# A change to a kernel

A Trainium2 kernel in raw Bass. Each change is traced through the code before it is run; then its result is given, and at the end why.

## The inputs

From the reference program:

~~~python
kernel_name = 'mk_lm_tower_d1_tok_ids768_r4_3e7bb3'
~~~

The reference program's inputs, by name, type and shape:

~~~text
x: int32 [64, 128]
fside_BSS_adj_cooc: float32 [64, 128, 128]
itok_BS_1_30519: int32 [64, 128]
fside_BSS_adj_het: float32 [64, 128, 128]
itok_BS_0_30521: int32 [64, 128]
fside_BSS_adj_isg: float32 [64, 128, 128]
itok_BS_1_30520: int32 [64, 128]
L0_tok_word_emb: float32 [30522, 192]
L0_tok_pos_emb: float32 [128, 192]
L0_tok_W_cooc: float32 [16, 192]
L0_tok_b_cooc: float32 [16]
L0_tok_W_het: float32 [16, 192]
L0_tok_b_het: float32 [16]
L0_tok_W_isg: float32 [16, 192]
L0_tok_b_isg: float32 [16]
L0_tok_W_proj: float32 [192, 240]
L0_tok_b_proj: float32 [192]
L0_tok_ln_gamma: float32 [192]
L0_tok_ln_beta: float32 [192]
L0_attn_w1: float32 [16, 3]
L0_attn_b1: float32 [16]
L0_attn_w2: float32 [16, 16]
L0_attn_b2: float32 [16]
L0_attn_w3: float32 [192, 16]
L0_attn_b3: float32 [192]
L0_attn_freq: float32 [16]
L0_attn_deltas_abs: float32 [192]
L0_attn_bias: float32 [192]
L0_ffn_Wr: float32 [8, 192]
L0_ffn_Wi: float32 [8, 768, 192]
L0_ffn_bi: float32 [8, 768]
L0_ffn_Wo: float32 [8, 192, 768]
L0_ffn_bo: float32 [8, 192]
~~~

## The kernel

This version passes the check below. Parts that the changes do not touch are left out, as marked.

~~~python
from contextlib import ExitStack
import concourse.bass as bass
from concourse import mybir
B, S, D = 64, 128, 192
V = 30522
GRAPHS, GD = 3, 16
E, F = 8, 768
D0 = 128
D1 = D - D0
PG = D1 + GRAPHS * GD
Q = 4
NQ = B // Q
FC = F // 128
WI, WO = 2 * F, FC * D
WE = WI + WO
UP, DOWN = WI + FC, WO + D
BLOB = UP + DOWN
XROW = 2 * D + 4
TS = 256
NT = (2 * B * S + E * (TS - 1)) // TS
NC = NT * TS // 128
CC = 8
NCH = D // CC
RING = 4
KG = GRAPHS * Q
QG = 4
GRP = QG * Q
NG = NQ // QG
XR = D // D1
HC = D // 2
PIECES = ((0, 8), (8, 24), (32, 32))
GROUPS = ((0, 32), (32, 32))
HALF = B // 2
RXN = 4
W3 = 3
WB = 2
ROUNDS = -(-NT // WB)
AHEAD = 3
RX = 4
TG = 16
TB = B // TG
PICKS = 2 * TB
ID_0 = float((127 + 7 - B) * S)
NFFT = 2 * S
EPS_TOK, EPS_LN = 1e-12, 1e-5
TWO_PI = 6.283185307179586
# ... lines 47 to 49 left out
MAGIC = 12582912.0
SPARE = TS
def tower(nc, t, out):
    fp32, bf16, i32, u32 = mybir.dt.float32, mybir.dt.bfloat16, mybir.dt.int32, mybir.dt.uint32
    ALU, ACT, AX = mybir.AluOpType, mybir.ActivationFunctionType, mybir.AxisListType
    ctx = ExitStack()
    with ctx:
        def sb(name, shape, dt=fp32):
            return ctx.enter_context(nc.sbuf_tensor(name, shape, dt))
        def sem(name):
            return ctx.enter_context(nc.semaphore(name))
        def repeat(ap, at, n):
            dims = [list(d) for d in ap.ap]
            dims.insert(at, [0, n])
            return bass.AP(tensor=ap.tensor, offset=ap.offset, ap=dims)
        def reverse(ap):
            dims = [list(d) for d in ap.ap]
            step, n = dims[-1]
            dims[-1] = [-step, n]
            return bass.AP(tensor=ap.tensor, offset=ap.offset + step * (n - 1), ap=dims)
        def after(eng, semaphore, value):
            if not isinstance(value, int) or value > 0:
                eng.wait_ge(semaphore, value)
        def steps(eng, n, body, first=1, last=0):
            for it in range(first):
                body(it)
            with eng.Fori(first, n - last) as it:
                body(it)
            for it in range(n - last, n):
                body(it)
        out_rows = out[0:B * S, :].rearrange("(b s) d -> b s d", s=S)
        kpad_d = nc.dram_tensor("kpad_d", (D, NFFT), fp32).ap()
        xtab_d = nc.dram_tensor("xtab_d", (B * S, XROW // 2), fp32).ap()
        blob_d = nc.dram_tensor("blob_d", (E, 128, BLOB), fp32).ap()
        def parts(room):
            up_w, down_w = room[:, 0:UP], room[:, UP:BLOB]
            return (up_w[:, 0:WI // 2].bitcast(bf16), up_w[:, WI // 2:WI].bitcast(bf16), up_w[:, WI:UP],
                    down_w[:, 0:WO // 2].bitcast(bf16), down_w[:, WO // 2:WO].bitcast(bf16), down_w[:, WO:DOWN])
        ident = sb("ident", [128, 128])
        identb = sb("identb", [128, 128], bf16)
        tri = sb("tri", [128, 128], bf16)
        ones_b = sb("ones_b", [128, 128], bf16)
        zero_f = sb("zero_f", [128, 2, D])
        iota_f = sb("iota_f", [128, 256])
        iota_r = sb("iota_r", [128, NC, 2], bf16)
# ... lines 95 to 97 left out
        cs = sb("cs", [128, 2, KG])
        ids_i = sb("ids_i", [128, 1 + GRAPHS, B], i32)
        wp0 = sb("wp0", [128, D])
        wp1 = sb("wp1", [PG, D])
# ... lines 102 to 109 left out
        filt = sb("filt", [128, 2, 4])
        net = sb("net", [16, 16 + D + 3 + 16 + S])
        w2T, w3T, net_cols = net[:, 0:16], net[:, 16:16 + D], net[:, 16 + D:19 + D]
        w1T, net_z = net[0:3, 19 + D:35 + D], net[0:3, 35 + D:35 + D + S]
        kT = sb("kT", [128, 2, NFFT])
        emb_g = sb("emb_g", [128, 2, Q, D])
        ev_g = sb("ev_g", [128, 2, GRAPHS, Q, D])
        adj_s = sb("adj_s", [128, 2, GRAPHS, Q, 128])
        gt_s = sb("gt_s", [128, 2, KG])
        xt0 = sb("xt0", [128, 2, Q * 128])
        xt1 = sb("xt1", [128, 2, Q * 128])
        ys = sb("ys", [128, 2, Q, D])
        stats = sb("stats", [128, GRP, 6])
        mv = sb("mv", [128, GRP, 2])
        rs = sb("rs", [128, 3, HALF])
        ln1 = sb("ln1", [128, Q])
        ln2 = sb("ln2", [128, 2, 2, Q])
        ln3 = sb("ln3", [128, 2, B])
        Hs = sb("Hs", [128, B, D])
        start = Hs[:, B - 8:B, :].rearrange("p b d -> p (b d)")
        share_w = Hs[:, B - 9, 0:128]
        pos, bproj = start[:, 0:D], start[:, D:2 * D]
        posT0, posT1 = start[:, 2 * D:2 * D + 128], start[0:D1, 2 * D + 128:2 * D + 256]
        dec = start[:, 2 * D + 256:2 * D + 512].rearrange("p (c t) -> p c t", c=2)
        sinb = start[0:16, 2 * D + 512:2 * D + 1152].rearrange("p (n t) -> p n t", n=5)
        U_room = sb("U", [128, max(D * B, B * XROW // 2)])
        U = U_room[:, 0:D * B]
        Ut = U.rearrange("p (c b) -> p c b", b=B)
        wst = sb("wst", [128, WE])
        blob = sb("blob", [128, BLOB])
        xrow_f = U_room[:, 0:B * XROW // 2].rearrange("p (b x) -> p b x", b=B)
# ... lines 141 to 154 left out
        def carve(n):
            at[0] += n
            assert at[0] <= 2 * GRAPHS * Q * D
            return rt[:, at[0] - n:at[0]]
        xn = carve(2 * Q * D).rearrange("p (a q d) -> p a q d", a=2, q=Q)
        def xn_of(i):
            return xn[:, i % RXN, :, :] if i % RXN < 2 else emb_g[:, i % RXN - 2, :, :]
        oh = carve(2 * E * B).rearrange("p (k b e) -> p k b e", k=2, e=E)
        sl = carve(E * B).rearrange("p (b e) -> p b e", e=E)
        ohb = sb("ohb", [128, E * B], bf16)
        cum = sb("cum", [128, E * B], bf16)
        def of_group(room, g):
            first, n = GROUPS[g]
            return room[:, E * first:E * (first + n)].rearrange("p (e b) -> p e b", e=E)
        cnt = carve(4 * E).rearrange("p (a e) -> p a e", a=4)
        slot = carve(2 * B)
        sloti = carve(3 * 2 * B).bitcast(i32).rearrange("p (a k b) -> p a k b", a=3, k=2)
        slq = sb("slq", [128, TG, 2, TB], bf16)
        slp = sb("slp", [128, TG, 2, TB], bf16)
        cnti = sb("cnti", [128, 2, E], i32)
        row_k = sb("row_k", [128, NC])
        row_o = carve(NC)
        id_f = carve(NC)
        id_g = sb("id_g", [128, NC], i32)
        id_s = sb("id_s", [128, NC], i32)
        eidr = carve(1)
        eid = sb("eid", [1, NT], i32)
        tp = old_adj[:, 0:2 * CC * 128].rearrange("p (a c t) -> p a c t", a=2, c=CC)
        seg = wst[:, 1600:1600 + E * HALF].rearrange("p (e b) -> p e b", e=E)
# ... lines 184 to 186 left out
        def sums(i):
            return bank[5 + i // 2][:, (i % 2) * NC:(i % 2 + 1) * NC]
# ... lines 189 to 191 left out
        def carve_h(n):
            at_h[0] += n
            assert at_h[0] <= D * B
            return flat[:, at_h[0] - n:at_h[0]]
# ... lines 196 to 203 left out
        bank = [ctx.enter_context(nc.psum_tensor(f"bank{i}", [128, 512], fp32)) for i in range(8)]
# ... lines 205 to 218 left out
        ev_in = [[sem(f"ev_in{p}{j}") for j in range(GRAPHS)] for p in range(2)]
        pool_turn = sem("pool_turn")
        sp_turn = sem("sp_turn")
        summed = sem("summed")
        colsum = sem("colsum")
        cs_ready = sem("cs_ready")
        emb_t = sem("emb_t")
        xt_ready = sem("xt_ready")
        gvec = sem("gvec")
        gt_ready = sem("gt_ready")
        gfeat = sem("gfeat")
        gfeat_ready = sem("gfeat_ready")
        proj = sem("proj")
        proj_read = sem("proj_read")
        ln_ready = sem("ln_ready")
        rows_done = sem("rows_done")
        moments_done = sem("moments_done")
        w_in = sem("w_in")
        w_hi = sem("w_hi")
        w_lo = sem("w_lo")
        w_out = sem("w_out")
        toep_in = [sem(f"toep_in{s}") for s in range(RING)]
        turned = sem("turned")
        conv = sem("conv")
        conv_read = sem("conv_read")
        rest_done = sem("rest_done")
        ln_done = sem("ln_done")
        hi_done = sem("hi_done")
        lo_done = sem("lo_done")
        xrow_out = sem("xrow_out")
        h_out = sem("h_out")
# ... lines 250 to 284 left out
        N_LOADS = 17
        def store_expert(eng, e):
            eng.wait_ge(w_lo, e + 1)
            eng.dma_start(blob_d[bass.ds(e, 1), :, :].rearrange("e p x -> p (e x)"), blob[:, :]).then_inc(w_out, 16)
        @block.sync
        def _(sp):
            n = [0]
            def load(dst, src):
                n[0] += 1
                sp.dma_start(dst, src).then_inc(loaded, 16)
# ... lines 295 to 316 left out
            def load_adj(i, p):
                for j in range(GRAPHS):
                    sp.dma_start(adj_s[:, p, j, :, :].rearrange("p r h -> p (r h)"),
                                 t["adj"][j][bass.ds(i * Q, Q), :, :].rearrange("b (c r) h -> (b c) (r h)", r=Q)).then_inc(adj_in[p], 16)
            def load_expert(e):
                sp.dma_start(wst[:, :], t["wsrc"][bass.ds(e, 1), :, :].rearrange("e p x -> p (e x)")).then_inc(w_in, 16)
                bi, bo = parts(blob)[2], parts(blob)[5]
                sp.dma_start(bi, t["bi"][bass.ds(e, 1), :, :].rearrange("e p x -> p (e x)")).then_inc(w_in, 16)
                sp.dma_start(bo,
                              t["bo"][bass.ds(e, 1), :, :].rearrange("e o x -> o (e x)").to_broadcast([128, D])).then_inc(w_in, 16)
            load_adj(0, 0)
            load_adj(1, 1)
            load_expert(0)
            with sp.Fori(0, NQ // 2 - 1) as it:
                for p in range(2):
                    sp.wait_ge(colsum, 2 * it + p + 1)
# ... lines 333 to 340 left out
            def load_toep(c, s):
                src = bass.AP(tensor=kpad_d.tensor, offset=c * (CC * NFFT), ap=[[1, 128], [NFFT, CC], [1, 128]])
                sp.dma_start(toep[:, s, :, :], src).then_inc(toep_in[s], 16)
            sp.wait_ge(gvec, NQ)
            for s in range(RING):
                load_toep(s, s)
# ... lines 347 to 351 left out
            def store_rows(g):
                sp.dma_start(out_rows[bass.ds(g * GRP, GRP), :, :].rearrange("b s d -> s b d"),
                             Hs[:, bass.ds(g * GRP, GRP), :]).then_inc(h_out, 16)
            def store_inputs(g):
                sp.wait_ge(wts_done, g // 2 + 1)
                sp.sem_inc(sp_turn, 1)
                sp.wait_ge(lo_done, QG * (g + 1))
                sp.sem_inc(sp_turn, 1)
                sp.dma_start(xtab_d[bass.ds(g * (GRP * S), GRP * S), :].rearrange("(b s) x -> s b x", s=S),
                             xrow_f[:, bass.ds(g * GRP, GRP), :]).then_inc(xrow_out, 16)
            sp.wait_ge(cast_done, 1)
            sp.dma_start(out[B * S:B * S + SPARE, :].rearrange("(a p) d -> p a d", a=2),
                         zero_f[:, :, :]).then_inc(h_out, 16)
            sp.wait_ge(conv_read, NCH)
            for g in range(NG):
# ... lines 367 to 372 left out
            def expert(q):
                return sp.value_load(eid[0:1, bass.ds(q, 1)], min_val=0, max_val=E - 1)
            def load_up(e, w):
                sp.dma_start(wbuf[w][:, 0:UP], blob_d[bass.ds(e, 1), :, 0:UP].rearrange("e p x -> p (e x)")).then_inc(wi_in[w], 16)
            def load_down(e, w):
                sp.dma_start(wbuf[w][:, UP:BLOB], blob_d[bass.ds(e, 1), :, UP:BLOB].rearrange("e p x -> p (e x)")).then_inc(wo_in[w], 16)
# ... lines 379 to 406 left out
        def _(pool):
            def gathers(i):
# ... lines 409 to 412 left out
                for b in range(Q):
                    pool.indirect_dma_start(emb_g[:, p, b, :], None, t["word_emb"],
                                            bass.IndirectOffsetOnAxis(ap=ids_i[:, 0, i * Q + b:i * Q + b + 1], axis=0)).then_inc(emb_in[p], 16)
                after(pool, gvec, i - 1)
                for j in range(GRAPHS):
                    landed = emb_in[p] if j < 2 else ev_in[p][0]
                    if j > 0:
                        pool.wait_ge(landed, 16 * Q * (i // 2 + 1))
                    for b in range(Q):
                        pool.indirect_dma_start(ev_g[:, p, j, b, :], None, t["word_emb"],
                                                bass.IndirectOffsetOnAxis(ap=ids_i[:, 1 + j, i * Q + b:i * Q + b + 1], axis=0)).then_inc(ev_in[p][j], 16)
            pool.wait_ge(ids_in, 16)
            for i in range(NQ):
                gathers(i)
            for c in range(D0 // CC, NCH):
# ... lines 428 to 430 left out
            def low(i):
                b = bass.ds(i * Q, Q)
                if i == 0:
                    pool.wait_ge(conv, NCH)
                turned_by = max(0, min(NQ, -(-((i + 1) * Q * XROW // 2 - 72 * B) // (Q * D1))))
                after(pool, xn_t, turned_by)
                rows, hi, lo = xn_of(i), xrow[:, b, 0:D], xrow[:, b, D:2 * D]
                pool.wait_ge(ln_done, i + 1)
                nc.gpsimd.tensor_copy(hi, rows).then_inc(hi_done, 1)
                pool.wait_ge(hi_done, i + 1)
                nc.gpsimd.tensor_tensor(lo[:, :, 0:D1], rows[:, :, D0:D], hi[:, :, D0:D], ALU.subtract)
                nc.gpsimd.tensor_tensor(lo[:, :, D1:D], rows[:, :, 0:D0], hi[:, :, 0:D0], ALU.subtract).then_inc(lo_done, 1)
            for i in range(NQ):
                low(i)
            def fetch(q):
                after(pool, hid, q - RX + 1)
                for h in range(2):
                    pool.indirect_dma_start(xg_f[:, q % RX, h, :], None, xtab_d,
                                            bass.IndirectOffsetOnAxis(ap=id_g[:, 2 * q + h:2 * q + h + 1], axis=0)).then_inc(xg_in[q % RX], 16)
            def add_rows(q):
                for h in range(2):
                    after(pool, scat[h], 16 * q)
                pool.wait_ge(yo_ready, q + 1)
                for h in range(2):
                    pool.indirect_dma_start(out, bass.IndirectOffsetOnAxis(ap=id_s[:, 2 * q + h:2 * q + h + 1], axis=0), yo[:, q % RX, h, :], None,
                                            compute_op=ALU.add).then_inc(scat[h], 16)
            pool.wait_ge(xrow_out, 16 * NG)
# ... lines 458 to 470 left out
        def _(pe):
            mm = nc.tensor.matmul
            pe.wait_ge(loaded, 16 * N_LOADS)
            mm(bank[7][0:16, 0:128], w1T, net_z, start=True, stop=True).then_inc(filt_step, 1)
            nc.tensor.transpose(bank[1][:, 0:128], pos[:, 0:D0], cst[:, 0:128])
            nc.tensor.transpose(bank[1][0:D1, 128:256], pos[:, D0:D], cst[:, 0:128]).then_inc(pos_t, 1)
            pe.wait_ge(pos_ts, 1)
            mm(bank[2][:, 0:D], posT0[:, :], wp0[:, :], start=True, stop=False)
            mm(bank[2][:, 0:D], posT1[:, :], wp1[0:D1, :], start=False, stop=True).then_inc(pos_t, 1)
            pe.wait_ge(cast_done, 1)
            for r in range(XR):
# ... lines 482 to 484 left out
            def filter_layer(n):
                pe.wait_ge(filt_in, n)
                if n == 1:
                    mm(bank[7][0:16, 128:256], w2T, sinb[:, 3, :], start=True, stop=True).then_inc(filt_step, 1)
                else:
                    mm(bank[7][:, 256:384], w3T[:, 0:D0], sinb[:, 4, :], start=True, stop=True)
                    mm(bank[7][0:D1, 384:512], w3T[:, D0:D], sinb[:, 4, :], start=True, stop=True).then_inc(filt_step, 1)
                    pe.wait_ge(kready, 2)
            def column_means(i, p):
                pe.wait_ge(summed, i + 1)
                after(pe, cs_ready, i)
                for j in range(GRAPHS):
                    k = p * KG + j * Q
                    last = mm(bank[0][:, k:k + Q], adj_s[:, p, j, 0, :], mean_w[:, :], start=True, stop=True)
                last.then_inc(colsum, 1)
            def turn_embeddings(it, i, p):
                after(pe, xt_ready, i)
                pe.wait_ge(emb_in[p], 16 * Q * (it + 1))
                for b in range(Q):
                    nc.tensor.transpose(bank[1][:, b * 128:(b + 1) * 128], emb_g[:, p, b, 0:D0], ident[:, :])
                    last = nc.tensor.transpose(bank[2][0:D1, b * 128:(b + 1) * 128], emb_g[:, p, b, D0:D], ident[:, :])
                last.then_inc(emb_t, 1)
            def graph_vectors(it, i, p):
                pe.wait_ge(cs_ready, i + 1)
                after(pe, gfeat_ready, i)
                for j in range(GRAPHS):
                    pe.wait_ge(ev_in[p][j], 16 * Q * (it + 1))
                    for b in range(Q):
                        k = j * Q + b
                        mm(bank[3][:, k:k + 1], ev_g[:, p, j, b, 0:D0], cs[:, p, k:k + 1], start=True, stop=True)
                        last = mm(bank[3][:, 16 + k:17 + k], ev_g[:, p, j, b, D - 128:D], cs[:, p, k:k + 1], start=True, stop=True)
                last.then_inc(gvec, 1)
            def graph_features(i):
                pe.wait_ge(gt_ready, i + 1)
                for j in range(GRAPHS):
                    for c in range(2):
                        last = mm(bank[3][:, 256:256 + Q], wg[:, c, j, :], gt_s[:, c, j * Q:(j + 1) * Q],
                                  start=j == 0 and c == 0, stop=j == GRAPHS - 1 and c == 1)
                last.then_inc(gfeat, 1)
            def project(i, p):
                after(pe, proj_read, i - 1)
                pe.wait_ge(gfeat_ready, i + 1)
                for b in range(Q):
                    ps = bank[4 + 2 * p + b // 2][:, (b % 2) * D:(b % 2 + 1) * D]
                    mm(ps, xt0[:, p, b * 128:(b + 1) * 128], wp0[:, :], start=True, stop=False)
                    last = mm(ps, xt1[0:PG, p, b * 128:(b + 1) * 128], wp1[:, :], start=False, stop=True)
                last.then_inc(proj, 1)
            def pair(it):
                for p in range(2):
                    i = 2 * it + p
                    opening = isinstance(it, int) and it == 0
                    turn_embeddings(it, i, p)
                    if not (isinstance(i, int) and i == NQ - 1):
                        column_means(i + 1, 1 - p)
                    graph_vectors(it, i, p)
                    graph_features(i)
                    if opening and p == 1:
                        filter_layer(2)
                    project(i, p)
                    if opening and p == 0:
                        filter_layer(1)
            column_means(0, 0)
            steps(pe, NQ // 2, pair, last=1)
            pe.wait_ge(rows_done, NQ)
            def chunk(it, s):
                c = it * RING + s
                pe.wait_ge(turned, c + 1)
                for k in range(CC):
                    n = 2 if k < CC - 1 else 1
                    last = mm(bank[6 + s % 2][:, k * B:(k + n) * B], tp[:, s % 2, k, :],
                              Ut[:, bass.ds(c * CC + k, n), :].rearrange("p c b -> p (c b)"), start=True, stop=True)
                last.then_inc(conv, 1)
            for s in range(RING):
                if s >= 2:
                    pe.wait_ge(conv_read, s - 1)
                chunk(0, s)
            with pe.Fori(1, NCH // RING) as it:
                for s in range(RING):
                    pe.wait_ge(conv_read, it * RING + s - 1)
                    chunk(it, s)
            def turn_quad(i):
                if i == 0:
                    pe.wait_ge(conv_read, NCH)
                after(pe, xnT_ready, i - 1)
                to = (bank[1], bank[2]) if i % 2 == 0 else (bank[5], bank[6])
                for h in range(Q // 2):
                    b = i * Q + 2 * h
                    if i == 0 and h == 0:
                        pe.wait_ge(rest_done, NCH - D0 // CC)
                    for c, part in enumerate((Hs[:, b, 0:D0], Hs[:, b + 1, 0:D0], rest_h[:, b:b + 2, :].rearrange("p b d -> p (b d)"))):
# ... lines 575 to 577 left out
            def score(i):
                p = i % 2
                g = next(k for k, (first, n) in enumerate(GROUPS) if i * Q < first + n)
                pe.wait_ge(xnT_ready, i + 1)
                after(pe, chosen, g - 1)
                for h in range(Q // 2):
                    at_h = (i * Q - GROUPS[g][0] + 2 * h) * E
                    for r in range(XR):
                        last = mm(bank[3 + g % 2][:, at_h:at_h + 128], xnT[:, p, XR * h + r, :], wr[:, r, :], start=r == 0, stop=r == XR - 1)
                last.then_inc(logits, 1)
            def rank(g):
                pe.wait_ge(hot_ready, g + 1)
                first, n = GROUPS[g]
                place = bank[7][:, E * first:E * (first + n)]
                by_row = lambda ap: ap.rearrange("p e b -> p b e")
                mm(place, tri[:, :], by_row(of_group(ohb, g)), start=True, stop=False)
                last = mm(place, ones_b[:, :], by_row(of_group(cum, g)), start=False, stop=g == 0)
                for k in range(g):
                    ends = of_group(cum, k)[:, :, GROUPS[k][1] - 1]
                    last = mm(place, ones_b[:, :], repeat(ends, 1, n), start=False, stop=k == g - 1)
                last = mm(bank[0][:, 0:E], ones_b[:, :], of_group(cum, g)[:, :, n - 1], start=g == 0, stop=g == len(GROUPS) - 1)
                last.then_inc(ranks, 1)
            pe.wait_ge(router_ready, 1)
            turn_quad(0)
            for i in range(NQ):
                if i + 1 < NQ:
                    turn_quad(i + 1)
                score(i)
            for g in range(len(GROUPS)):
                rank(g)
            pe.wait_ge(experts_at, 1)
            nc.tensor.transpose(bank[1][0:1, 0:128], eidr, ident[:, :]).then_inc(eid_turned, 1)
            zero_b = zero_f[:, 0, 0:64].bitcast(bf16)
            ramp = iota_r[:, :, :].rearrange("p n i -> p (n i)")[:, 0:2 * NC]
            for x in (5, 6):
                mm(bank[x][:, 0:2 * NC], zero_b, ramp, start=True, stop=False)
            for g in range(TG):
                pe.wait_ge(hot_p_ready, g + 1)
                pe.wait_ge(hot_s_ready, g + 1)
                for i in range(PICKS):
                    last = mm(sums(i % TB), hot_p[:, g % 2, i // 2, :, i % 2], hot_s[:, g % 2, i // 2, :, i % 2], start=False, stop=False)
                last.then_inc(pick_used, 1)
            for x in (5, 6):
                last = mm(bank[x][:, 0:2 * NC], zero_b, ramp, start=False, stop=True)
            last.then_inc(table, 1)
            pe.wait_ge(ids_done, 1)
            xT_ps = bank[0][:, :].bitcast(bf16)
            def turn_rows(q):
                pe.wait_ge(xg_in[q % RX], 32 * (q // RX + 1))
                for h in range(2):
                    for c in range(3):
                        last = nc.tensor.transpose(xT_ps[:, c * TS + h * 128:c * TS + h * 128 + 128],
                                                   xg[:, q % RX, h, c * 128:(c + 1) * 128], identb[:, :])
                last.then_inc(xg_t, 1)
            def up_tile(q):
# ... lines 633 to 637 left out
                for f in range(FC):
                    if f % 2 == 0:
                        after(pe, gelu, FC // 2 * (q - 1) + f // 2 + 1)
                    ps = bank[2 + f // 2][:, (f % 2) * TS:(f % 2 + 1) * TS]
                    a = slice(f * 128, (f + 1) * 128)
                    r = slice(F + f * 128, F + (f + 1) * 128)
                    mm(ps, hi[:, a], x0, start=True, stop=False)
                    mm(ps, hi[:, a], x2, start=False, stop=False)
                    mm(ps, lo[:, a], x0, start=False, stop=False)
                    mm(ps, hi[:, r], x1, start=False, stop=False)
                    last = mm(ps, lo[:, r], x1, start=False, stop=True)
                    if f % 2:
                        last.then_inc(up, 1)
            def down_tile(q):
# ... lines 652 to 654 left out
                pe.wait_ge(hid, q + 1)
                after(pe, biased, q - W3 + 1)
                for h in range(2):
                    ps = bank[5 + w][:, h * D:(h + 1) * D]
# ... lines 659 to 674 left out
        def _(act):
            f = nc.scalar.activation
            act.wait_ge(pos_t, 1)
            f(posT0[:, :], bank[1][:, 0:128], ACT.Copy)
            f(posT1[:, :], bank[1][0:D1, 128:256], ACT.Copy).then_inc(pos_ts, 1)
            def filter_sine(n):
                act.wait_ge(filt_arg, n + 1)
                f(sinb[:, 3 + n, :], sinb[:, 2, :], ACT.Sin).then_inc(filt_in, 1)
            def filter_decay():
                trow = cst[:, 512:640]
                f(dec[:, 0, :], trow, ACT.Exp, scale=filt[:, 0, 3:4])
                f(dec[0:D1, 1, :], trow[0:D1, :], ACT.Exp, scale=filt[0:D1, 1, 3:4]).then_inc(dec_done, 1)
            filter_sine(0)
            act.wait_ge(cast_done, 1)
            act.wait_ge(loaded, 16 * N_LOADS)
            def column_copy(i, p):
                act.wait_ge(colsum, i + 1)
                after(act, gvec, i - 1)
                f(cs[:, p, :], bank[0][:, p * KG:(p + 1) * KG], ACT.Copy).then_inc(cs_ready, 1)
            def embedding_copy(i, p):
                act.wait_ge(emb_t, i + 1)
                after(act, proj, i - 1)
                f(xt0[:, p, :], bank[1][:, :], ACT.Copy)
                f(xt1[0:D1, p, :], bank[2][0:D1, :], ACT.Copy).then_inc(xt_ready, 1)
            def graphs(i, p):
                act.wait_ge(gvec, i + 1)
                f(gt_s[:, 0, :], bank[3][:, 0:KG], ACT.Copy)
                f(gt_s[:, 1, :], bank[3][:, 16:16 + KG], ACT.Copy).then_inc(gt_ready, 1)
                act.wait_ge(gfeat, i + 1)
                f(xt1[D1:PG, p, :].rearrange("p (b s) -> p b s", b=Q), repeat(bank[3][D1:PG, 256:256 + Q], 2, 128), ACT.Relu,
                  bias=gbias[D1:PG, :]).then_inc(gfeat_ready, 1)
            def normal(i, p):
                act.wait_ge(ln_ready, i + 1)
                for b in range(Q):
                    last = f(Ut[:, :, bass.ds(i * Q + b, 1)].rearrange("p c b -> p (c b)"),
                             Hs[:, bass.ds(i * Q + b, 1), :].rearrange("p b d -> p (b d)"), ACT.Identity,
                             scale=ln2[:, p, 0, b:b + 1], bias=ln2[:, p, 1, b:b + 1])
                last.then_inc(rows_done, 1)
            def split_hi(e):
                act.wait_ge(w_in, 48 * (e + 1))
                f(parts(blob)[0], wst[:, 0:WI], ACT.Copy)
                f(parts(blob)[3], wst[:, WI:WE], ACT.Copy).then_inc(w_hi, 1)
            def pairs(it):
                for p in range(2):
                    i = 2 * it + p
                    embedding_copy(i, p)
                    if not (isinstance(i, int) and i == NQ - 1):
                        column_copy(i + 1, 1 - p)
                    graphs(i, p)
                    if isinstance(i, int) and i == 0:
                        filter_decay()
                        filter_sine(1)
                    if p:
                        split_hi(it)
                    if not (isinstance(i, int) and i == 0):
                        normal(i - 1, 1 - p)
                if not (isinstance(it, int) and it > 0):
                    store_expert(act, it)
            column_copy(0, 0)
            steps(act, NQ // 2, pairs, last=1)
            def turn(it, s):
                act.wait_ge(toep_in[s], 16 * (it + 1))
                after(act, conv, it * RING + s - 1)
                f(tp[:, s % 2, :, :], reverse(toep[:, s, :, :]), ACT.Copy).then_inc(turned, 1)
            turn(0, 0)
            turn(0, 1)
            normal(NQ - 1, 1)
            for s in range(2, RING):
                turn(0, s)
            with act.Fori(1, NCH // RING) as it:
                for s in range(RING):
                    turn(it, s)
            def seeds(k):
                first, n = PIECES[k]
                b = slice(first, first + n)
                act.wait_ge(var_ready, k + 1)
                f(seed[:, 1, b], seed[:, 0, b], ACT.Sqrt, scale=-2.0).then_inc(seed_ready, 1)
            def row_part(b):
                i = b // Q
                if b % Q == 0:
                    act.wait_ge(moments_done, next(k for k, (first, n) in enumerate(PIECES) if b < first + n) + 1)
                    after(act, lo_done, i - RXN + 1)
                last = f(xn_of(i)[:, b % Q, :], Hs[:, b, :], ACT.Identity, scale=ln3[:, 0, b:b + 1], bias=ln3[:, 1, b:b + 1])
                if b % Q == Q - 1:
                    last.then_inc(ln_done, 1)
            def turned_parts(i):
                p = i % 2
                src = (bank[1], bank[2]) if p == 0 else (bank[5], bank[6])
                act.wait_ge(xn_t, i + 1)
                after(act, logits, i - 1)
                f(xnT[:, p, 0:4, :], src[0][:, :].rearrange("p (c n) -> p c n", c=4), ACT.Copy)
                f(xnT[:, p, 4:6, :], src[1][:, 0:256].rearrange("p (c n) -> p c n", c=2), ACT.Copy).then_inc(xnT_ready, 1)
            def gap_exp(h):
                act.wait_ge(gap_ready, h + 1)
                b = slice(h * HALF, (h + 1) * HALF)
                f(wsm[:, 1, b], wsm[:, 0, b], ACT.Exp).then_inc(exp_done, 1)
            f(junk[:, :], mean_w[:, 0:1], ACT.Sqrt)
            done = 0
            for i in range(NQ):
                turned_parts(i)
                if i in (0, 5, 12):
                    seeds((0, 5, 12).index(i))
                if i == NQ - 1:
                    gap_exp(0)
                while done < min(3 * (i - 1), 8 + 3 * max(0, i - 6)):
# ... lines 780 to 786 left out
            for g in range(TG):
                act.wait_ge(hot_q_ready, g + 1)
                after(act, pick_used, g - 1)
                for k in range(2):
                    m = slice(k * TB // 2, (k + 1) * TB // 2)
                    last = f(hot_s[:, g % 2, m, :, :], hot_q[:, g % 2, m, :, :], ACT.Copy, scale=powers[:, k, g:g + 1])
                last.then_inc(hot_s_ready, 1)
            act.wait_ge(h_out, 16 * (NG + 1))
            def hidden(q, w):
                bi = parts(wbuf[q % WB])[2]
                for c in range(0, FC, 2):
                    act.wait_ge(up, FC // 2 * q + c // 2 + 1)
                    for d in (c, c + 1):
                        ps = bank[2 + c // 2][:, (d % 2) * TS:(d % 2 + 1) * TS]
                        f(hh[w][:, d, :], ps, ACT.Gelu, bias=bi[:, d:d + 1])
                        last = f(hf[w][:, d, :], ps, ACT.Gelu, bias=bi[:, d:d + 1])
                    last.then_inc(gelu, 1)
            for q in range(NT):
                after(act, down, q - W3 + 1)
                hidden(q, q % W3)
        @block.vector
        def _(dve):
# ... lines 809 to 811 left out
            v.tensor_copy(ident[:, :], cst[:, 0:128])
            v.tensor_copy(identb[:, :], cst[:, 0:128])
            v.tensor_scalar(tri[:, :], cst[:, 128:256], -1.0, None, ALU.add)
            v.tensor_copy(iota_f[:, :], cst[:, 256:512])
            v.tensor_copy(iota_r[:, :, :], repeat(cst[:, 256:256 + NC], 2, 2))
            v.memset(ones_b[:, :], 1.0)
            v.memset(zero_f[:, :, :], 0.0)
            v.memset(mean_w[:, :], 0.0)
            for h in range(2):
# ... lines 821 to 824 left out
            v.memset(onesf[:, :], 1.0)
            v.tensor_scalar(rev_e[:, :], cst[:, 256:256 + E], -1.0, float(E), ALU.mult, ALU.add)
            fence()
            for b in range(Q):
# ... lines 829 to 831 left out
            for j in range(GRAPHS):
                for c, first in ((0, 0), (1, 128 - D1)):
                    v.memset(wg[first:128, c, j, 0:D1 + j * GD], 0.0)
                    v.memset(wg[first:128, c, j, D1 + (j + 1) * GD:128], 0.0)
            v.tensor_scalar(filt[:, 0, 3:4], filt[:, 0, 0:1], -1.0, None, ALU.mult)
            v.tensor_scalar(filt[0:D1, 1, 3:4], filt[0:D1, 1, 0:1], -1.0, None, ALU.mult).then_inc(cast_done, 1)
            def filter_argument(n):
                dve.wait_ge(filt_step, n + 1)
                fence()
                v.tensor_scalar(sinb[:, 0, :], bank[7][0:16, n * 128:(n + 1) * 128], net_cols[:, n:n + 1], net_cols[:, 2:3], ALU.add, ALU.mult)
                fence()
                v.tensor_scalar(sinb[:, 1, :], sinb[:, 0, :], 1.0 / TWO_PI, MAGIC, ALU.mult, ALU.add)
                fence()
                v.tensor_scalar(sinb[:, 1, :], sinb[:, 1, :], MAGIC, None, ALU.subtract)
                src = sinb[:, 0, :]
                if n:
                    dve.wait_ge(filt_in, n)
                for c in (C1, C2, C3):
                    fence()
                    v.scalar_tensor_tensor(sinb[:, 2, :], sinb[:, 1, :], -c, src, ALU.mult, ALU.add)
                    src = sinb[:, 2, :]
                fence()
                v.tensor_scalar(sinb[:, 2, :], sinb[:, 2, :], 3.1415925, -3.1415925, ALU.min, ALU.max).then_inc(filt_arg, 1)
            def filter_taps():
                dve.wait_ge(filt_step, 3)
                dve.wait_ge(dec_done, 1)
                for c, n in ((0, D0), (1, D1)):
                    kk = kT[0:n, c, 0:S]
                    v.tensor_scalar(kk, bank[7][0:n, 256 + 128 * c:384 + 128 * c], filt[0:n, c, 1:2], 1.0 / NFFT, ALU.add, ALU.mult)
                    fence()
                    v.tensor_tensor(kk, kk, dec[0:n, c, :], ALU.mult)
                    fence()
                    v.tensor_tensor(kT[0:n, c, S - 1:S], kT[0:n, c, S - 1:S], filt[0:n, c, 2:3], ALU.add).then_inc(kready, 1)
            dve.wait_ge(pos_t, 2)
            v.tensor_tensor(posb[:, :], bank[2][:, 0:D], bproj[:, :], ALU.add).then_inc(pos_done, 1)
            dve.wait_ge(router_mean, 1)
            for h in range(2):
                e = slice(h * E, (h + 1) * E)
                half = slice(h * D1, (h + 1) * D1)
                v.tensor_tensor(wr[:, h, e], wr[:, h, e], bank[5][:, e], ALU.subtract)
                last = v.tensor_tensor(wr[half, 2, e], wr[half, 2, e], bank[5][half, e], ALU.subtract)
            last.then_inc(router_ready, 1)
            def rsqrt(n, out_ap, eps):
                y, t, x = rs[:, 0, 0:n], rs[:, 1, 0:n], rs[:, 2, 0:n]
                v.tensor_scalar(x, mv[:, 0:n, 1], eps, None, ALU.add)
                fence()
                v.tensor_scalar(y.bitcast(i32), x.bitcast(i32), 1, None, ALU.logical_shift_right)
                v.tensor_scalar(x, x, -0.5, None, ALU.mult)
                fence()
                v.tensor_scalar(y.bitcast(i32), y.bitcast(i32), -1.0, float(0x5F3759DF), ALU.mult, ALU.add)
                for step in range(3):
                    fence()
                    v.tensor_tensor(t, y, y, ALU.mult)
                    fence()
                    v.tensor_tensor(t, t, x, ALU.mult)
                    fence()
                    v.scalar_tensor_tensor(out_ap if step == 2 else y, t, 1.5, y, ALU.add, ALU.mult)
                fence()
            def aggregate(n):
                fence()
                for b in range(n):
                    v.bn_aggr(mv[:, b, :], stats[:, b, :])
                fence()
            def moments(n, src):
                for b in range(n):
                    v.bn_stats(stats[:, b, :], src(b))
                aggregate(n)
            def rows(i, p):
                dve.wait_ge(proj, i + 1)
                for h in range(Q // 2):
                    last = v.tensor_tensor(ys[:, p, 2 * h:2 * h + 2, :], bank[4 + 2 * p + h][:, 0:2 * D].rearrange("p (b d) -> p b d", b=2),
                                           repeat(posb[:, :], 1, 2), ALU.add)
                last.then_inc(proj_read, 1)
                fence()
                moments(Q, lambda b: ys[:, p, b, :])
                rsqrt(Q, ln1[:, :], EPS_TOK)
                h = lambda b: Hs[:, bass.ds(i * Q + b, 1), :].rearrange("p b d -> p (b d)")
                for b in range(Q):
                    v.scalar_tensor_tensor(ys[:, p, b, :], ys[:, p, b, :], mv[:, b, 0:1], gamma[:, :], ALU.subtract, ALU.mult)
                fence()
                for b in range(Q):
                    v.scalar_tensor_tensor(h(b), ys[:, p, b, :], ln1[:, b:b + 1], beta[:, :], ALU.mult, ALU.add)
                fence()
                moments(Q, h)
                after(dve, rows_done, i - 1)
                rsqrt(Q, ln2[:, p, 0, :], EPS_LN)
                v.scalar_tensor_tensor(ln2[:, p, 1, :], mv[:, 0:Q, 0], -1.0, ln2[:, p, 0, :], ALU.mult, ALU.mult).then_inc(ln_ready, 1)
                fence()
            def split_lo(e):
                dve.wait_ge(w_hi, e + 1)
                hi_up, lo_up, _, hi_down, lo_down, _ = parts(blob)
                v.tensor_tensor(lo_up, wst[:, 0:WI], hi_up, ALU.subtract)
                v.tensor_tensor(lo_down, wst[:, WI:WE], hi_down, ALU.subtract).then_inc(w_lo, 1)
            def row_sums(i, p, turn):
                dve.wait_ge(adj_in[p], 16 * GRAPHS * turn)
                a = adj_s[:, p, :, :, :]
                v.tensor_tensor(a[:, :, 0:2, :], a[:, :, 0:2, :], a[:, :, 2:4, :], ALU.add)
                fence()
                v.tensor_tensor(a[:, :, 0, :], a[:, :, 0, :], a[:, :, 1, :], ALU.add).then_inc(summed, 1)
            row_sums(0, 0, 1)
            row_sums(1, 1, 1)
            filter_argument(0)
            def pairs(it):
                if not (isinstance(it, int) and it == NQ // 2 - 1):
                    row_sums(2 * it + 2, 0, it + 2)
                rows(2 * it, 0)
                if isinstance(it, int) and it == 0:
                    filter_argument(1)
                    filter_taps()
                if not (isinstance(it, int) and it > 0):
                    split_lo(it)
                if not (isinstance(it, int) and it == NQ // 2 - 1):
                    row_sums(2 * it + 3, 1, it + 2)
                rows(2 * it + 1, 1)
            steps(dve, NQ // 2, pairs, last=1)
            split_lo(E - 1)
            fence()
            v.memset(seg[:, :, :], 1.0)
            fence()
            v.memset(seg[:, :, 0:1], 0.0)
            def add_conv(it, s):
                c = it * RING + s
                dve.wait_ge(conv, c + 1)
                h = Hs[:, :, bass.ds(c * CC, CC)]
                v.tensor_tensor(h, h, bank[6 + s % 2][:, :].rearrange("p (c b) -> p b c", b=B), ALU.add).then_inc(conv_read, 1)
            fence()
            def block_stats(r, places):
                for b in places:
                    v.bn_stats(hstats[:, b, r, :], Hs[:, b:b + 1, r * D1:(r + 1) * D1].rearrange("p b d -> p (b d)"))
# ... lines 961 to 973 left out
            def variances(k):
                first, n = PIECES[k]
                block_stats(2, range(first, first + n))
                fence()
                for b in range(first, first + n):
                    v.bn_aggr(hmv[:, b, :], hstats[:, b, :, :])
                fence()
                b = slice(first, first + n)
                v.tensor_scalar(seed[:, 0, b], hmv[:, b, 1], EPS_LN, -0.5, ALU.add, ALU.mult).then_inc(var_ready, 1)
            def scales(k):
                first, n = PIECES[k]
                b = slice(first, first + n)
                dve.wait_ge(seed_ready, k + 1)
                t = rs[:, 0, 0:n]
                v.reciprocal(seed[:, 2, b], seed[:, 1, b])
                fence()
                v.tensor_tensor(t, seed[:, 2, b], seed[:, 2, b], ALU.mult)
# ... lines 991 to 1019 left out
            def hot_sum(g):
                first, n = GROUPS[g]
                b = slice(first, first + n)
                flat_e = lambda ap: ap.rearrange("p e b -> p (e b)")
                v.tensor_tensor(of_group(ohb, g).rearrange("p e b -> p b e"), oh[:, 0, b, :], oh[:, 1, b, :], ALU.add)
                fence()
                v.tensor_tensor_scan(flat_e(of_group(cum, g)), flat_e(seg), flat_e(of_group(ohb, g)), 0.0,
                                     ALU.mult, ALU.add).then_inc(hot_ready, 1)
            def gaps(h):
                b = slice(h * HALF, (h + 1) * HALF)
                v.tensor_tensor(wsm[:, 0, b], wsm[:, 0, b], ln3[:, 0, b], ALU.mult).then_inc(gap_ready, 1)
            def shares(h):
                b = slice(h * HALF, (h + 1) * HALF)
                dve.wait_ge(exp_done, h + 1)
                v.tensor_scalar(wsm[:, 2, b], wsm[:, 1, b], 1.0, None, ALU.add)
                fence()
                v.reciprocal(wsm[:, 3, b], wsm[:, 2, b])
                fence()
                v.tensor_copy(xrow_f[:, b, D], wsm[:, 3, b])
                v.scalar_tensor_tensor(xrow_f[:, b, D + 1], wsm[:, 1, b], 1.0, wsm[:, 3, b], ALU.subtract, ALU.mult).then_inc(wts_done, 1)
# ... lines 1040 to 1080 left out
            def one_hot(out, places, g, width):
                here = places[:, g, :, :].rearrange("p k (m i) -> p (k m) i", i=2)
                return v.tensor_tensor(out, repeat(iota_r[:, 0:width, :], 1, PICKS // 2), repeat(here, 2, width), ALU.is_equal)
            for g in range(TG):
# ... lines 1085 to 1088 left out
                if g == 1:
                    dve.wait_ge(eid_turned, 1)
                    v.tensor_scalar(eid[:, :], bank[1][0:1, 0:NT], float(E - 1), None, ALU.min).then_inc(eid_done, 1)
            dve.wait_ge(table, 1)
            v.tensor_scalar(id_f, sums(0), 2.0 ** -B, None, ALU.mult)
# ... lines 1094 to 1113 left out
            def transposed(q, w):
                dve.wait_ge(xg_t, q + 1)
                v.tensor_copy(xgT[:, w, :, :], bank[0][:, :].bitcast(bf16)[:, 0:3 * TS].rearrange("p (c n) -> p c n", c=3)).then_inc(xgT_ready, 1)
            def weights(q, w):
                for h in range(2):
                    v.scalar_tensor_tensor(wk[:, w, h:h + 1], xg_f[:, q % RX, h, D + 1:D + 2], row_k[:, 2 * q + h:2 * q + h + 1],
                                           xg_f[:, q % RX, h, D:D + 1], ALU.mult, ALU.add)
            def split_hidden(q, w, blocks):
                for c in blocks:
                    dve.wait_ge(gelu, FC // 2 * q + c // 2 + 1)
                    last = v.tensor_tensor(hl[w][:, c:c + 2, :], hf[w][:, c:c + 2, :], hh[w][:, c:c + 2, :], ALU.subtract)
                return last
            def bias_out(q):
                w, x = q % W3, q % RX
                for h in range(2):
                    after(dve, scat[h], 16 * (q - RX + 1))
                dve.wait_ge(down, q + 1)
                v.tensor_tensor(yo[:, x, :, :], bank[5 + w][:, 0:2 * D].rearrange("p (h d) -> p h d", h=2),
                                repeat(parts(wbuf[q % WB])[5], 1, 2), ALU.add).then_inc(biased, 1)
                fence()
                for h in range(2):
                    last = v.tensor_scalar(yo[:, x, h, :], yo[:, x, h, :], wk[:, w, h:h + 1], None, ALU.mult)
                last.then_inc(yo_ready, 1)
# ... lines 1137 to 1148 left out
def kernel(**inputs):
# ... lines 1150 to 1153 left out
    L = "L0_tok_"
# ... lines 1155 to 1158 left out
    cst = np.concatenate([np.eye(128, dtype=np.float32), (r[:, None] < r[None, :]).astype(np.float32),
                          np.tile(np.arange(256, dtype=np.float32), (128, 1)), np.tile(t[::-1], (128, 1)), r[:, None],
# ... lines 1161 to 1187 left out
    for name, x in arrays.items():
        feeds[f"in_{name}"] = np.ascontiguousarray(x)
        handles[name] = nc.dram_tensor(f"in_{name}", x.shape, mybir.dt.from_np(x.dtype), kind="ExternalInput").ap()
    handles["adj"] = [handles[f"adj{j}"] for j in range(GRAPHS)]
    out = nc.dram_tensor("out_0", (B * S + SPARE, D), mybir.dt.float32, kind="ExternalOutput").ap()
# ... lines 1193 to 1196 left out
~~~

## The check

Each version is built for the chip and then run in the instruction-level simulator with its race detector on. The run must end, and the outputs must be finite and agree with the reference within bounds. A version can fail by a data race, a semaphore race, a deadlock, NaN or inf, wrong values, a read of memory that it has not written, or a refusal by the build. The simulator fills memory that was never written with NaN and refuses most reads of bytes that still belong to an earlier tile. The race detector takes semaphore waits and drains, with what follows from them, as order. Queue order serves between TensorE's matmuls and transposes, except in the row-tile case below; on another engine it does not order a compute instruction's write after an earlier compute instruction's read, whatever the distance. It also counts as data races, when nothing orders them, two engines on one PSUM bank and 32-partition quadrant, reads included; two matmuls from different row tiles of one tiling mode into one bank and quadrant; and two Pool instructions in which different Q7 cores both read or both write the same 16 partitions, the cores being counted from each operand's start partition. A wait on an engine's compute instruction covers its earlier compute instructions. Most reads of SBUF or PSUM bytes last written under another tensor's name are refused, padding included.

## Change 1, to the kernel above

~~~diff
--- before.py
+++ after.py
@@ -122,6 +122,7 @@
         stats = sb("stats", [128, GRP, 6])
         mv = sb("mv", [128, GRP, 2])
         rs = sb("rs", [128, 3, HALF])
+        spread = sb("spread", [128, 2, Q])
         ln1 = sb("ln1", [128, Q])
         ln2 = sb("ln2", [128, 2, 2, Q])
         ln3 = sb("ln3", [128, 2, B])
@@ -231,6 +232,8 @@
         proj = sem("proj")
         proj_read = sem("proj_read")
         ln_ready = sem("ln_ready")
+        spread_in = sem("spread_in")
+        spread_out = sem("spread_out")
         rows_done = sem("rows_done")
         moments_done = sem("moments_done")
         w_in = sem("w_in")
@@ -529,22 +532,34 @@
                     mm(ps, xt0[:, p, b * 128:(b + 1) * 128], wp0[:, :], start=True, stop=False)
                     last = mm(ps, xt1[0:PG, p, b * 128:(b + 1) * 128], wp1[:, :], start=False, stop=True)
                 last.then_inc(proj, 1)
+            zero_b = zero_f[:, 0, 0:64].bitcast(bf16)
+            def idle_passes(n):
+                for _ in range(n):
+                    mm(bank[7][:, 0:128], zero_b, ident_rows, start=True, stop=True)
+            ident_rows = identb[:, :]
             def pair(it):
                 for p in range(2):
                     i = 2 * it + p
                     opening = isinstance(it, int) and it == 0
+                    closing = isinstance(it, int) and it == NQ // 2 - 1
                     turn_embeddings(it, i, p)
+                    graph_vectors(it, i, p)
                     if not (isinstance(i, int) and i == NQ - 1):
                         column_means(i + 1, 1 - p)
-                    graph_vectors(it, i, p)
+                    if closing:
+                        idle_passes(12)
                     graph_features(i)
                     if opening and p == 1:
                         filter_layer(2)
+                    if closing:
+                        idle_passes(12)
                     project(i, p)
                     if opening and p == 0:
                         filter_layer(1)
             column_means(0, 0)
             steps(pe, NQ // 2, pair, last=1)
+            pe.wait_ge(spread_in, 2 * NQ - 1)
+            idle_passes(80)
             pe.wait_ge(rows_done, NQ)
             def chunk(it, s):
                 c = it * RING + s
@@ -607,7 +622,6 @@
                 rank(g)
             pe.wait_ge(experts_at, 1)
             nc.tensor.transpose(bank[1][0:1, 0:128], eidr, ident[:, :]).then_inc(eid_turned, 1)
-            zero_b = zero_f[:, 0, 0:64].bitcast(bf16)
             ramp = iota_r[:, :, :].rearrange("p n i -> p (n i)")[:, 0:2 * NC]
             for x in (5, 6):
                 mm(bank[x][:, 0:2 * NC], zero_b, ramp, start=True, stop=False)
@@ -696,13 +710,18 @@
                 after(act, proj, i - 1)
                 f(xt0[:, p, :], bank[1][:, :], ACT.Copy)
                 f(xt1[0:D1, p, :], bank[2][0:D1, :], ACT.Copy).then_inc(xt_ready, 1)
-            def graphs(i, p):
+            def vector_copy(i):
                 act.wait_ge(gvec, i + 1)
                 f(gt_s[:, 0, :], bank[3][:, 0:KG], ACT.Copy)
                 f(gt_s[:, 1, :], bank[3][:, 16:16 + KG], ACT.Copy).then_inc(gt_ready, 1)
+            def features(i, p):
                 act.wait_ge(gfeat, i + 1)
                 f(xt1[D1:PG, p, :].rearrange("p (b s) -> p b s", b=Q), repeat(bank[3][D1:PG, 256:256 + Q], 2, 128), ACT.Relu,
                   bias=gbias[D1:PG, :]).then_inc(gfeat_ready, 1)
+            def roots(i):
+                for k in range(2):
+                    act.wait_ge(spread_in, 2 * i + k + 1)
+                    f(spread[:, 1, :], spread[:, 0, :], ACT.Sqrt).then_inc(spread_out, 1)
             def normal(i, p):
                 act.wait_ge(ln_ready, i + 1)
                 for b in range(Q):
@@ -718,9 +737,12 @@
                 for p in range(2):
                     i = 2 * it + p
                     embedding_copy(i, p)
+                    if not (isinstance(i, int) and i == 0):
+                        roots(i - 1)
+                    vector_copy(i)
                     if not (isinstance(i, int) and i == NQ - 1):
                         column_copy(i + 1, 1 - p)
-                    graphs(i, p)
+                    features(i, p)
                     if isinstance(i, int) and i == 0:
                         filter_decay()
                         filter_sine(1)
@@ -738,6 +760,7 @@
                 f(tp[:, s % 2, :, :], reverse(toep[:, s, :, :]), ACT.Copy).then_inc(turned, 1)
             turn(0, 0)
             turn(0, 1)
+            roots(NQ - 1)
             normal(NQ - 1, 1)
             for s in range(2, RING):
                 turn(0, s)
@@ -871,21 +894,18 @@
                 v.tensor_tensor(wr[:, h, e], wr[:, h, e], bank[5][:, e], ALU.subtract)
                 last = v.tensor_tensor(wr[half, 2, e], wr[half, 2, e], bank[5][half, e], ALU.subtract)
             last.then_inc(router_ready, 1)
-            def rsqrt(n, out_ap, eps):
-                y, t, x = rs[:, 0, 0:n], rs[:, 1, 0:n], rs[:, 2, 0:n]
-                v.tensor_scalar(x, mv[:, 0:n, 1], eps, None, ALU.add)
-                fence()
-                v.tensor_scalar(y.bitcast(i32), x.bitcast(i32), 1, None, ALU.logical_shift_right)
-                v.tensor_scalar(x, x, -0.5, None, ALU.mult)
-                fence()
-                v.tensor_scalar(y.bitcast(i32), y.bitcast(i32), -1.0, float(0x5F3759DF), ALU.mult, ALU.add)
-                for step in range(3):
-                    fence()
-                    v.tensor_tensor(t, y, y, ALU.mult)
-                    fence()
-                    v.tensor_tensor(t, t, x, ALU.mult)
-                    fence()
-                    v.scalar_tensor_tensor(out_ap if step == 2 else y, t, 1.5, y, ALU.add, ALU.mult)
+            def rsqrt(out_ap, eps, turn):
+                y, t, x = rs[:, 0, 0:Q], rs[:, 1, 0:Q], rs[:, 2, 0:Q]
+                v.tensor_scalar(spread[:, 0, :], mv[:, 0:Q, 1], eps, None, ALU.add).then_inc(spread_in, 1)
+                v.tensor_scalar(x, mv[:, 0:Q, 1], eps, -0.5, ALU.add, ALU.mult)
+                dve.wait_ge(spread_out, turn)
+                v.reciprocal(y, spread[:, 1, :])
+                fence()
+                v.tensor_tensor(t, y, y, ALU.mult)
+                fence()
+                v.tensor_tensor(t, t, x, ALU.mult)
+                fence()
+                v.scalar_tensor_tensor(out_ap, t, 1.5, y, ALU.add, ALU.mult)
                 fence()
             def aggregate(n):
                 fence()
@@ -904,7 +924,7 @@
                 last.then_inc(proj_read, 1)
                 fence()
                 moments(Q, lambda b: ys[:, p, b, :])
-                rsqrt(Q, ln1[:, :], EPS_TOK)
+                rsqrt(ln1[:, :], EPS_TOK, 2 * i + 1)
                 h = lambda b: Hs[:, bass.ds(i * Q + b, 1), :].rearrange("p b d -> p (b d)")
                 for b in range(Q):
                     v.scalar_tensor_tensor(ys[:, p, b, :], ys[:, p, b, :], mv[:, b, 0:1], gamma[:, :], ALU.subtract, ALU.mult)
@@ -914,7 +934,7 @@
                 fence()
                 moments(Q, h)
                 after(dve, rows_done, i - 1)
-                rsqrt(Q, ln2[:, p, 0, :], EPS_LN)
+                rsqrt(ln2[:, p, 0, :], EPS_LN, 2 * i + 2)
                 v.scalar_tensor_tensor(ln2[:, p, 1, :], mv[:, 0:Q, 0], -1.0, ln2[:, p, 0, :], ALU.mult, ALU.mult).then_inc(ln_ready, 1)
                 fence()
             def split_lo(e):
@@ -934,9 +954,10 @@
             def pairs(it):
                 if not (isinstance(it, int) and it == NQ // 2 - 1):
                     row_sums(2 * it + 2, 0, it + 2)
+                if isinstance(it, int) and it == 0:
+                    filter_argument(1)
                 rows(2 * it, 0)
                 if isinstance(it, int) and it == 0:
-                    filter_argument(1)
                     filter_taps()
                 if not (isinstance(it, int) and it > 0):
                     split_lo(it)
~~~

### Trace

1. Hunks in order.
 - SBUF tensor `spread` [128, 2, Q], 32 bytes per partition; semaphores `spread_in`, `spread_out`.
 - PE: `zero_b` moves up; `idle_passes(n)` writes `bank[7][:, 0:128]`; `graph_vectors` now precedes `column_means`; two 12-pass idles when `it == NQ // 2 - 1`; 80 passes after the loop behind `spread_in >= 2 * NQ - 1`.
 - ACT: `graphs` splits into `vector_copy` and `features`; `roots(i - 1)` comes before `vector_copy(i)`; `roots(NQ - 1)` follows two turns.
 - DVE: `rsqrt` takes a Sqrt from ACT, then one Newton step; `filter_argument(1)` moves ahead of `rows(0, 0)`.

2. `spread` handshake. In `rows(i)` DVE writes `spread[:, 0, :]` twice, taking `spread_in` to 2i+1 and 2i+2. ACT waits for the same numbers and raises `spread_out` to 2i+1 and 2i+2, which DVE awaits as `turn`. For i=0 the values are 1, 2; for i=7 they are 15, 16; for i=15 they are 31, 32. Could the second write of half 0 overtake ACT's read? No: DVE has already passed `dve.wait_ge(spread_out, turn)` for the first. Could ACT rewrite half 1 before `v.reciprocal` read it? ACT's next root waits on a later `spread_in`, which follows that reciprocal on DVE, and a wait on a compute instruction covers its engine's earlier compute instructions. Each semaphore has a single incrementing engine.

3. Arithmetic of `rsqrt`. `x` is -0.5(var+eps), `y` is 1/sqrt, `t` is y²·x = -0.5, and (t+1.5)·y is the Newton step. Variance plus eps is positive, so there is no NaN. The fences stand before `t` reads `y` and before each later dependent read. The Sqrt table's error is small by the Trainium skill's ScalarE page, and the step reduces it further.

4. Does `filter_argument(1)` before `rows(0, 0)` hang? It needs `filt_step` 2, raised by `filter_layer(1)` after `project(0, 0)`. That project has no `proj_read` wait (`after(pe, proj_read, -1)`), and needs `gfeat_ready` 1. ACT's step 0 runs embedding copy, vector copy, column copy 1 and features with no `roots`, so nothing there needs `rows(0)`. `column_means(1, 1)` needs `summed` 2, which both early `row_sums` supply. `filter_layer(1)` needs `filt_in` 1 from `filter_sine(0)`. ACT's `filter_sine(1)` then finds `filt_arg` 2. No cycle appears.

5. Does `roots(i - 1)` before `vector_copy(i)` close a cycle? `rows(i-1)` needs `proj` i, and `project(i-1)` precedes everything of PE step i. Its second half needs `rows_done >= i - 2`, met by `normal(i-3)` at the end of ACT step i-2. `split_lo(it)` waits on `split_hi(it)` in ACT step 2it+1, after `roots(2it)`, whose `rows(2it)` comes before `split_lo(it)` on DVE. `column_means(2it+2)` needs `row_sums(2it+2)`, before `rows(2it)`. The order is acyclic for it=0, 3 and 7.

6. The swap of `graph_vectors` and `column_means`. Bank 0: `column_means(i+1)` still waits `cs_ready >= i+1`, so `column_copy(i)` has finished reading. Bank 3: `graph_vectors(i)` waits `gfeat_ready >= i`, and `graph_features(i)` waits `gt_ready >= i+1`. `gt_s` is rewritten only after `gfeat` i. All of these are ordered.

7. Operands of the idle matmul: `zero_b` is 64 fp32 columns viewed as 128 bf16, stationary 128x128; `identb` is bf16. Both are written on DVE before `cast_done`, and PE waits for `cast_done`. The output is 128 fp32 columns of one bank, which is legal.

8. Who else uses bank 7 at the closing trip? `project` has `ps = bank[4 + 2 * p + b // 2]`; for p=1 and b=2, 3 that is bank 7, columns 0:384. So `project(13, 1)` puts batches 2 and 3 there, and DVE's `rows(13, 1)` reads `bank[4 + 2 * p + h]` at h=1, which is bank 7, before `proj_read` reaches 14.

9. Is that read ordered before the first idle of i=14? PE after `project(13)` meets these waits:
 - `turn_embeddings(14)`: `xt_ready >= 14`, set by `embedding_copy(13)`, and `emb_in[0] >= 512`, from a Pool gather. Part of `gathers` is left out; the printed waits are on `ids_in`, `gvec` and gather completions.
 - `graph_vectors(14)`: `cs_ready >= 15`, from `column_copy(14)` in ACT step 13, after only `roots(12)`; `gfeat_ready >= 14`, from `features(13)`; and gather completions.
 - `column_means(15, 1)`: `summed >= 16`, from `row_sums(15)`, which DVE issues before `rows(13)` in trip 6; and `cs_ready >= 15` again.
None follows `rows(13)`. The wait that would, `proj_read >= 14`, belongs to `project(15)`, while `project(14)` asks only for 13. The `gt_ready >= 15` wait does imply `roots(13)`, hence those reads, but it stands inside `graph_features(14)`, after `idle_passes(12)`.

10. So PE writes `bank[7][:, 0:128]` with zeros while DVE may be reading batch 2 of step 13 from the same columns. The Trainium skill's PSUM page says that a TensorE write against a VectorE read on one bank and quadrant is a collision, which hardware does not arbitrate. Wrong values for that batch could follow as well if the zeros land first.

11. Remaining idles. The second one at i=14 and both at i=15 stand after `gt_ready >= 15`, so `rows(13)` has read; `project(15)` writes bank 7 later on the same queue. The 80 passes wait `spread_in >= 31`, raised after `rows(15)` read its banks. The filter's bank 7 reads ended at trip 0.

12. Weighing: the handshake, moved filter work and reordered matmuls hold. The first closing idle overwrites bank 7 with no wait behind `rows(13)`, on any schedule, because no semaphore path exists in the printed lines. The forecast is a data race on PSUM bank 7, reported before any output comparison.

Verdict before the run: it fails with a data race (chance of passing: 4 in 100).

### Result

The version failed with a data race.

~~~text
PsumBankConflict: PSUM bank conflict (core 0): PE WRITE(bank7) and the earlier DVE READ(bank7) both use PSUM bank 7, partitions 0-31, and nothing orders them: the earlier instruction is DVE instruction #616 and engine PE is only synchronized with DVE instructions through #614.
Prior Instruction I-11608 : DVE TensorTensor out=[dt.float32@ys_set+1152:[[1536, 128], [1, 384]]] in=[dt.float32@bank7_set:[[512, 128], [1, 384]], dt.float32@posb_set:[[192, 128], [0, 2], [1, 192]]] op=AluOpType.add  update:S[proj_read]++1
Current Instruction I-2868 :  PE Matmult out=[dt.float32@bank7_set:[[512, 128], [1, 128]]] in=[dt.bfloat16@identb_set:[[128, 128], [1, 128]], dt.bfloat16@zero_f_set:[[768, 128], [1, 128]]] start_tensor_calc=True stop_tensor_calc=True tile_size=(128, 128) tile_position=(0, 0) 
~~~

## Trying a fix

Step 9 found this: DVE #616 is `rows(13)`'s h=1 read (`ys` element 1152 is p=1, b=2); #614 fits `row_sums(15)` behind `summed`. PE I-2868 is the first closing idle. It needs `proj_read` at 14, `NQ - 2`, before the passes.

~~~diff
--- before.py
+++ after.py
@@ -548,4 +548,5 @@
                         column_means(i + 1, 1 - p)
                     if closing:
+                        pe.wait_ge(proj_read, NQ - 2)
                         idle_passes(12)
                     graph_features(i)
~~~

The increment to 14 sits on the very bank 7 read in the message, so the idle follows it. `rows(13)` needs only `proj` 14, already issued by PE, and roots 27 and 28 come after that read, so no cycle appears. At i=15 the count is already met; later increments follow the counted ones on DVE. The 80 passes stand behind `spread_in` 31. The remaining risk is a fault hidden later, in left-out lines or in the values. Chance of passing: 88 in 100.

The patched version passed the check.

The run confirms that this wait clears the reported conflict and that no second fault appears in the simulator; the patched version was not run on a chip. It cures the fault. The first closing idle gives up its overlap with `rows(13)`'s reads; at i = 15 the wait is already met. "`rows(13)` needs only `proj` 14" holds for the adds alone: `rsqrt` also has `dve.wait_ge(spread_out, turn)`.

## Why change 1 failed

The deciding rule is in the check and in the Trainium skill's PSUM page: two engines on one bank and quadrant need an order between them. That page says that a TensorE write overlapping a VectorE read there raises `PSUM_COLLISION` and mostly gives the reader wrong data, so a run on a chip can end in that error with wrong values (not run). Before the change, `after(pe, proj_read, i - 1)` in `project` protected this bank.

The trace in hindsight. The forecast was right, and step 9 decided it: PE's waits before the first closing idle reach `row_sums(15)` but not `rows(13)`. That step partly rested on left-out `gathers` lines and said so. The patched version keeps the `spread` handshake, the moved `filter_argument(1)`, the reordered `graph_vectors` and all the idle passes on bank 7, so its pass supports steps 2 to 6 in the simulator, and what step 11 says of the 80 passes and the filter's reads, though no run tested those parts alone. It does not test step 11's reason for the other closing idles, because the added wait now also orders them behind `rows(13)`'s reads.

To carry over. When matmuls, dummy ones included, are added to a PSUM bank, find every access by another engine to the quadrants that they write, reads and writes alike, and check that waits or drains, with what follows from them, order each access against the added matmuls. A wait further down the same queue does not put an earlier read before an added matmul.
